# A change to a kernel

A Trainium2 kernel in raw Bass. Each change is traced through the code before it is run; then its result is given, and at the end why.

## The inputs

From the reference program:

~~~python
kernel_name = 'mk_vit_tower_d1_tok_img256_94b556'
~~~

The reference program's inputs, by name, type and shape:

~~~text
x: float32 [8, 3, 512, 512]
L0_tok_Wp: float32 [768, 256]
L0_tok_bp: float32 [256]
L0_tok_W1: float32 [2, 256]
L0_tok_b1: float32 [256]
L0_tok_W2: float32 [256, 256]
L0_tok_b2: float32 [256]
L0_attn_ln_gamma: float32 [256]
L0_attn_ln_beta: float32 [256]
L0_attn_W_qkv: float32 [768, 256]
L0_attn_W_gate: float32 [256, 256]
L0_attn_b_gate: float32 [256]
L0_attn_W_final: float32 [256, 256]
L0_attn_b_final: float32 [256]
L0_ffn_W1: float32 [256, 1024]
L0_ffn_b1: float32 [1024]
L0_ffn_Wg: float32 [1024, 8]
L0_ffn_bg: float32 [8]
L0_ffn_Wd: float32 [8, 1024, 256]
L0_ffn_bd: float32 [8, 256]
~~~

## The kernel

This version passes the check below. Parts that the changes do not touch are left out, as marked.

~~~python
from contextlib import ExitStack
import concourse.bass as bass
from concourse import mybir
F32 = mybir.dt.float32
F32R = mybir.dt.float32r
I32 = mybir.dt.int32
ALU = mybir.AluOpType
ACT = mybir.ActivationFunctionType
AX_X = mybir.AxisListType.X
P = 128
IMAGES = 8
TOKENS = 1024
TILES = TOKENS // P
ALL_TILES = IMAGES * TILES
D = 256
DC = D // P
KC = 3 * 16 * 16 // P
HALF = TOKENS // 2
HEADS, HD = 8, 32
GROUPS = HEADS // 4
STEPS = HEADS * TILES
HID = 1024
HC = HID // P
EXPERTS = 8
SLOTS = ALL_TILES + EXPERTS
ROW = HID + D
RING = 6
STAGED = 2
BLK = 32
CB = HALF // BLK
WD_BUFFERS = 4
WD_PIECES = 2 * EXPERTS
G_STEPS = STEPS // GROUPS
PR = 8
SR = 2
O_BANK, SPARE = 4, 6
EPS = 1e-5
SCALE = float(HD) ** -0.5
def vit_layer_kernel(nc, x, w_patch, pos_in, pos_w1, pos_w2, pos_bias, ln_gamma, ln_beta, w_qk, w_v,
# ... lines 40 to 42 left out
    block_view = token_rows.rearrange("(b h j r) d -> b h r j d", b=IMAGES, h=2, r=BLK)
    rows_view = token_rows.rearrange("(b t p) d -> b p t d", b=IMAGES, t=TILES)
    out_rows = out.rearrange("b t d -> (b t) d")
    with ExitStack() as ctx:
        def sem(name):
            return ctx.enter_context(nc.semaphore(name))
        def tensor(stack, name, shape, dt=F32):
            return stack.enter_context(nc.sbuf_tensor(name, shape, dt))
        ps = ctx.enter_context(nc.psum_tensor("ps", [P, 8, 512], F32))
        ident = tensor(ctx, "ident", [P, P])
        wf1 = tensor(ctx, "wf1", [P, 2, DC, HID], F32R)
# ... lines 54 to 60 left out
        tid = tensor(ctx, "tid", [P, ALL_TILES])
        col = tensor(ctx, "col", [P, P])
        sa = ExitStack()
        wp = tensor(sa, "wp", [P, KC, D])
        wqk = tensor(sa, "wqk", [P, DC, 2 * D])
        wv = tensor(sa, "wv", [P, DC, D])
        wg = tensor(sa, "wg", [P, DC, D])
        wfin = tensor(sa, "wfin", [P, DC, D])
        wr = tensor(sa, "wr", [P, HC, 32])
        posb = tensor(sa, "posb", [P, TILES, D])
        vecs = tensor(sa, "vecs", [P, 3, DC])
        gamma, beta, bgate = vecs[:, 0, :], vecs[:, 1, :], vecs[:, 2, :]
        hbgate = tensor(sa, "hbgate", [P, DC])
        bfin = tensor(sa, "bfin", [P, D])
        pick = tensor(sa, "pick", [P, EXPERTS])
        xt = tensor(sa, "xt", [P, 2, KC, P])
# ... lines 77 to 83 stand in the diff
        v = tensor(sa, "v", [P, TILES, D])
        vs = tensor(sa, "vs", [P, 2, 4, HD])
        bst = tensor(sa, "bst", [P, 3, TILES, 6])
        mv = tensor(sa, "mv", [P, 3, TILES, 2])
        rstd = tensor(sa, "rstd", [P, 3, TILES])
        vare = tensor(sa, "vare", [P, 3, TILES])
        half_neg = tensor(sa, "half_neg", [P, 2, TILES])
# ... lines 91 to 97 stand in the diff
        pr = tensor(turned, "pr", [P, PR, TOKENS])
        turned.close()
        rear = ExitStack()
        nt_high = tensor(rear, "nt_high", [P, DC, TOKENS], F32R)
        nt_low = tensor(rear, "nt_low", [P, DC, TOKENS], F32R)
        staged_b = tensor(rear, "staged_b", [P, CB, 4, BLK])
        ht = tensor(rear, "ht", [P, HC, HALF])
        rear.close()
        lt = xt[:].rearrange("p a k n -> p (a k n)")[:, 0:HALF]
        staged = (staged_b, staged_a)
        posin = pr[0:3, 0, :]
        posw1 = pr[0:3, 1, 0:D]
        sa.close()
        sc = ExitStack()
        slot_prob = tensor(sc, "slot_prob", [P, SLOTS])
        slot_from = tensor(sc, "slot_from", [P, SLOTS], I32)
        slot_to = tensor(sc, "slot_to", [P, SLOTS], I32)
        slot_expert = tensor(sc, "slot_expert", [P, SLOTS], I32)
        wd = tensor(sc, "wd", [P, 2, EXPERTS, HC, D], F32R)
        bd = tensor(sc, "bd", [P, EXPERTS, D], F32R)
        sb = ExitStack()
        wd_raw = tensor(sb, "wd_raw", [P, WD_BUFFERS, HC // 2, D])
# ... lines 120 to 126 left out
        oh = tensor(sb, "oh", [P, ALL_TILES, EXPERTS])
        tot = tensor(sb, "tot", [P, ALL_TILES, EXPERTS])
        run = tensor(sb, "run", [P, ALL_TILES, EXPERTS])
        red = tensor(sb, "red", [P, 4, ALL_TILES])
        onesf = tensor(sb, "onesf", [P, ALL_TILES])
        cnt_i = tensor(sb, "cnt_i", [P, 2, EXPERTS], I32)
        cnt = tensor(sb, "cnt", [P, 3, EXPERTS])
        slot_f = tensor(sb, "slot_f", [P, 2, SLOTS])
        place_f = tensor(sb, "place_f", [P, ALL_TILES])
        low_i = tensor(sb, "low_i", [P, ALL_TILES], I32)
        bd_raw = tensor(sb, "bd_raw", [EXPERTS, D])
        bd_parts = tensor(sb, "bd_parts", [EXPERTS, 2, D], F32R)
        sb.close()
        hg = tensor(sc, "hg", [P, 2, 2, HC, P], F32R)
        rows = tensor(sc, "rows", [P, RING, ROW])
        sc.close()
# ... lines 143 to 149 stand in the diff
                     "wf1_high hu_done row_out0 row_out1 bd_zero row_in0 row_in1 row_in2 row_in3 "
                     "row_in4 row_in5 gt_mm hg_high hg_low y_mm y_ready y_out0 y_out1 slots_in").split():
            S[name] = sem(name)
        def both(name):
            return S[name + "0"], S[name + "1"]
        x_in = both("x_in")
        stacked = [[S[f"stack{g}{hh}"] for hh in range(4)] for g in range(GROUPS)]
        qk_parts = qk[:].rearrange("p w a t -> p (w a) t")
        STACK = ((0, 3, 2), (1, 3, 1), (0, 4, 3))
        y_out = both("y_out")
        row_in = [S[f"row_in{i}"] for i in range(RING)]
        row_out = [S[f"row_out{i}"] for i in range(STAGED)]
        wd_in = [S[f"wd_in{i}"] for i in range(WD_BUFFERS)]
# ... lines 163 to 170 stand in the diff
        N_CONSTS, N_EARLY = 12, 7
        def wait(eng, name, value):
            if not isinstance(value, int) or value > 0:
                eng.wait_ge(S[name] if isinstance(name, str) else name, value)
        def hold(eng, name, value):
            if not isinstance(value, int):
                value = eng.to_reg(value)
                eng.wait_ge(S["setup"], 1)
            wait(eng, name, value)
        def over_images(eng, body):
            for b in range(IMAGES):
                body(b, b % 2, b > 0, b < IMAGES - 1)
        def over_pairs(eng, count, body):
            body(0)
            with eng.Fori(1, count) as j:
# ... lines 186 to 194 stand in the diff
        NORM_AT = {2 + t: t for t in range(TILES)}
        SCALE_AT = {4 * i + 4: i for i in range(15) if i != 7}
        WEIGH_AT = {k: [(i, j) for i in range(15) if i != 7 for j in range(4)
                        if k == min(4 * i + 5 + j // 2 * 2, (i // TILES + 1) * G_STEPS - 1)] for k in range(STEPS)}
        assert max(EMBED_AT) < G_STEPS and max(LOW0_AT) < STEPS
        block = ctx.enter_context(nc.Block())
        @block.sync
        def _(sp):
            for dst, src in ((posin, pos_in), (posw1, pos_w1)):
                sp.dma_start(dst, src).then_inc(S["pos_in0"], 16)
            for t in range(2):
                sp.dma_start(xt[:, t], x[0, t]).then_inc(x_in[t], 16)
            for t in range(2, TILES):
                sp.dma_start(x_first[:, t - 2], x[0, t]).then_inc(S[f"x_first{t // 2 - 1}"], 16)
            for dst, src in ((vecs[:, 0, :], ln_gamma), (vecs[:, 1, :], ln_beta), (vecs[:, 2, :], b_gate),
                             (ident[:], identity), (wqk[:], w_qk), (wv[:], w_v), (wg[:], w_gate)):
# ... lines 211 to 221 left out
            def store_hidden(b, u):
                hf, kg = u // 2, u % 2
                hold(sp, "hu_done", b * 16 + 4 * u + 4)
                for i in range(P // BLK):
                    at_col = kg * HALF + i * P
# ... lines 227 to 229 left out
            def load_stack(b, g):
                hold(sp, "qk_lo", b * 8 + 4 * (g + 1))
                hold(sp, "score_mm", b * STEPS + g * G_STEPS)
# ... lines 233 to 237 left out
            def image(b, par, before, after):
                load_stack(b, 0)
                if after:
# ... lines 241 to 245 left out
                if before:
# ... lines 247 to 249 left out
            for u in range(4):
                store_hidden(IMAGES - 1, u)
            sp.wait_ge(S["lg_done"], 2 * IMAGES)
            sp.wait_ge(S["h_out"], 16 * IMAGES)
            for i in range(STAGED):
                sp.wait_ge(row_out[i], 16 * IMAGES * 8)
            sp.dma_start(bd_raw[:], b_down).then_inc(S["bd_raw_in"], 16)
            def load_down(j):
                for i in range(WD_BUFFERS):
                    hold(sp, "wd_low", j * WD_BUFFERS + i + 1 - WD_BUFFERS)
                    piece = w_down[j * WD_BUFFERS + i].rearrange("(i n) k d -> k n i d", n=BLK)
                    for k in range(P // BLK):
                        sp.dma_start(wd_raw[k * BLK:(k + 1) * BLK, i], piece[k]).then_inc(wd_in[i], 16)
# ... lines 263 to 272 left out
        def _(pool):
# ... lines 274 to 287 left out
            def front(b, par):
                root_1(b)
                h = hres[:, par]
                hold(pool, "a_ready", b + 1)
                nc.gpsimd.tensor_tensor(h, h, a[:], ALU.add).then_inc(S["h_sum"], 1)
                wait(pool, "h_sum", b + 1)
                nc.gpsimd.tensor_tensor(h, h, bfin[:, None, :].broadcast_to([P, TILES, D]), ALU.add
                                        ).then_inc(S["ha_ready"], 1)
            def store_rear(b, par):
                hold(pool, "fin_h", b * 4 + 4)
# ... lines 298 to 300 left out
            def image(b, par, before, after):
                if before:
                    root_3(b - 1)
                if before:
                    store_rear(b - 1, 1 - par)
                if after:
                    front(b + 1, 1 - par)
            over_images(pool, image)
            root_3(IMAGES - 1)
            store_rear(IMAGES - 1, (IMAGES - 1) % 2)
# ... lines 311 to 322 left out
            pool.wait_ge(S["h_out"], 16 * IMAGES)
            pool.wait_ge(S["bd_in"], 16 * 2 * EXPERTS)
            for i in range(STAGED):
                pool.wait_ge(row_out[i], 16 * IMAGES * 8)
# ... lines 327 to 344 left out
        def _(pe):
            mm = nc.tensor.matmul
            def spare(j):
                return ps[:, SPARE + j % 2, :]
            def position(t):
                o = ps[:, 4 + t // 2, (t % 2) * D:(t % 2 + 1) * D]
                for c in range(DC):
                    last = mm(o, posr[:, c, t * P:(t + 1) * P], posw2[:, c, :], start=(c == 0), stop=(c == DC - 1),
                              skip_group_check=True)
                last.then_inc(S["pos_mm2"], 1)
            def first_embed(t):
                if t < 2:
                    wait(pe, x_in[t], 16)
                elif t % 2 == 0:
                    wait(pe, f"x_first{t // 2 - 1}", 32)
                source = xt[:, t] if t < 2 else x_first[:, t - 2]
                for k in range(KC):
                    last = mm(ps[:, t // 2, (t % 2) * D:(t % 2 + 1) * D], source[:, k, :], wp[:, k, :],
                              start=(k == 0), stop=(k == KC - 1), skip_group_check=True)
                last.then_inc(S["emb_mm"], 1)
            pe.wait_ge(S["pos_in0"], 16 * 2)
            for c in range(DC):
                for hf in range(2):
                    mm(ps[:, 4 + 2 * c + hf, :], posw1[:, c * P:(c + 1) * P], posin[:, hf * HALF:(hf + 1) * HALF],
# ... lines 369 to 372 left out
            pe.wait_ge(S["pos_in1"], 16 * 2)
            pe.wait_ge(S["pos_relu"], 4)
            for t in range(4):
                position(2 * t)
                position(2 * t + 1)
                first_embed(t + 4)
            def embed(b, t, part):
                if part == 0:
                    wait(pe, x_in[t % 2], b * 64 - 32 + 16 * (t // 2))
                    if t >= 2:
                        wait(pe, "emb_h", b * TILES + t - 1)
                for k in range(2 * part, 2 * part + 2):
                    last = mm(spare(t)[:, 0:D], xt[:, t % 2, k, :], wp[:, k, :], start=(k == 0), stop=(k == KC - 1))
                if part == 2:
                    last.then_inc(S["emb_mm"], 1)
            def turn(b, j):
# ... lines 389 to 395 stand in the diff
                                               src[:, 4 * hf + t, c * P:(c + 1) * P], ident[:])
                last.then_inc(S["tr_mm"], 1)
            def project(b, g, j, c):
                hf, w = j // 2, j % 2
                if j >= 2 and c == 0:
                    wait(pe, "qk_lo", b * 8 + 4 * g + j - 1)
                last = mm(spare(j), wqk[:, c, w * D + g * P:w * D + (g + 1) * P],
                          nt[:, c, hf * HALF:(hf + 1) * HALF], start=(c == 0), stop=(c == DC - 1))
                if c == DC - 1:
                    last.then_inc(S["qk_mm"], 1)
            def score(b, k):
                g, i, hh = k // G_STEPS, (k % G_STEPS) // 4, k % 4
                if k % G_STEPS < 4:
                    wait(pe, stacked[g][hh], (b + 1) * 3 * 16)
                if k >= SR:
                    wait(pe, "exp_done", b * STEPS + k - SR + 1)
                for j in range(2):
                    last = mm(ps[:, 2 * (k % SR) + j, :], stq[:, hh, i * P:(i + 1) * P],
                              stk[:, hh, j * 512:(j + 1) * 512], start=True, stop=True)
                last.then_inc(S["score_mm"], 1)
            def weigh(b, gi, j):
# ... lines 417 to 420 left out
                        wait(pe, "og_ready", b * 4 + 2 * (gi // TILES))
                for hh in range(4):
                    last = mm(ps[32 * hh:32 * hh + 32, O_BANK + j // 2, (j % 2) * D:(j % 2 + 1) * D], vs[:, gi % 2, hh, :],
                              pr[:, (4 * gi + hh) % PR, j * D:(j + 1) * D],
                              start=(i == 0 and j % 2 == 0), stop=(i == TILES - 1), skip_group_check=True)
                if j == 3:
                    last.then_inc(S["pv_mm"], 1)
            def values(b, g, h):
                if g == 0:
                    wait(pe, "qk_lo", b * 8 + 3 + h)
                else:
                    wait(pe, "v_read", b * 4 + h + 1)
                for t in range(4):
                    for c in range(DC):
                        last = mm(spare(h)[:, t * P:(t + 1) * P], nt[:, c, (4 * h + t) * P:(4 * h + t + 1) * P],
# ... lines 436 to 444 stand in the diff
                wait(pe, "og_ready", b * 4 + 4)
# ... lines 446 to 458 stand in the diff
                wait(pe, "xn_ready", b + 1)
                for j in range(4):
                    hf, c = j // 2, j % 2
                    if j % 2 == 0:
                        wait(pe, "exp_done", exps - 1 + j // 2)
                    for t in range(4):
                        last = nc.tensor.transpose(ps[:, j, t * P:(t + 1) * P],
                                                   n[:, 4 * hf + t, c * P:(c + 1) * P], ident[:])
                    last.then_inc(S["xt_mm"], 1)
            def hidden(b, hf, k, bank):
                half = slice(hf * HALF, (hf + 1) * HALF)
                for c in range(DC):
                    w_high, w_low = wf1[:, 0, c, k * P:(k + 1) * P], wf1[:, 1, c, k * P:(k + 1) * P]
                    mm(spare(bank), w_high, nt_high[:, c, half], start=(c == 0), stop=False)
                    mm(spare(bank), w_high, nt_low[:, c, half], start=False, stop=False)
                    last = mm(spare(bank), w_low, nt_high[:, c, half], start=False, stop=(c == DC - 1))
                last.then_inc(S["ff_mm"], 1)
            def partial_logits(b, hf, bank):
                wait(pe, "ff_act", b * 16 + 8 * hf + 8)
                for k in range(HC):
                    cg = 32 * (k % 4)
                    last = mm(spare(bank)[cg:cg + 32, :], wr[:, k, :], ht[:, k, :], start=(k < 4), stop=(k >= 4))
                last.then_inc(S["lg_mm"], 1)
            def turn_logits(b, hf, bank):
                wait(pe, "lt_ready", b * 2 + hf + 1)
                for t in range(4):
                    last = mm(spare(bank)[:, t * EXPERTS:(t + 1) * EXPERTS], lt[:, t * P:(t + 1) * P], pick[:],
                              start=True, stop=True)
                last.then_inc(S["lg2_mm"], 1)
            def router(b):
                for k in range(HC):
                    if k == 0:
                        wait(pe, "xt_read", b * 4 + 4)
                    if k >= 2:
                        wait(pe, "ff_act", b * 16 + k - 1)
                    hidden(b, 0, k, k)
                partial_logits(b, 0, 0)
                hidden(b, 1, 0, 1)
                turn_logits(b, 0, 0)
                for k in range(1, HC):
                    if k == 2:
                        wait(pe, "lg_done", b * 2 + 1)
                    else:
                        wait(pe, "ff_act", b * 16 + 8 + (k - 1 if k > 2 else 1))
                    hidden(b, 1, k, 1 if k == 1 else k)
            def front_start(b):
# ... lines 505 to 511 stand in the diff
                for h in range(2):
                    values(b, 0, h)
            pe.wait_ge(S["early"], 16 * N_EARLY)
            front_start(0)
            pe.wait_ge(S["consts"], 16 * N_CONSTS)
            def image(b, par, before, after):
                values(b, 1, 0)
                if before:
                    for j in range(4):
                        weigh(b - 1, 15, j)
# ... lines 522 to 540 stand in the diff
                            weigh(b, 7, j)
                        if before:
                            router(b - 1)
                    score(b, k)
                    if before and k == G_STEPS + 1:
                        partial_logits(b - 1, 1, 0)
                    if before and k == G_STEPS + 2:
                        turn_logits(b - 1, 1, 1)
# ... lines 549 to 574 stand in the diff
                    for gi, j in WEIGH_AT[k]:
                        weigh(b, gi, j)
            over_images(pe, image)
            for j in range(4):
                weigh(IMAGES - 1, 15, j)
            final(IMAGES - 1)
            pe.wait_ge(S["fin_h"], IMAGES * 4)
            norm_turn(IMAGES - 1, IMAGES * STEPS)
            router(IMAGES - 1)
            partial_logits(IMAGES - 1, 1, 0)
            turn_logits(IMAGES - 1, 1, 1)
            pe.wait_ge(S["r_oh"], 1)
            oh_flat = oh[:].rearrange("p t e -> p (t e)")
            mm(ps[:, 0, :], up[:], oh_flat, start=True, stop=True)
            mm(ps[:, 1, :], ones[:].bitcast(F32), oh_flat, start=True, stop=True).then_inc(S["r_mm"], 1)
            def sort(j, first, last):
                for i in range(2):
                    wait(pe, "val_ready", j * 2 + i + 1)
                    for t in range(8):
                        done = mm(ps[:, 2, 0:2 * SLOTS], row_hot[:, i, t, :], slot_val[:, i, t],
                                  start=(first and i == 0 and t == 0), stop=(last and i == 1 and t == 7),
# ... lines 596 to 604 left out
            def turn_rows(s):
                for c in range(2):
# ... lines 607 to 609 left out
                    for q in range(4):
                        last = nc.tensor.transpose(ps[:, 2 * (s % 2) + c, q * P:(q + 1) * P],
                                                   rows[:, s % RING, (4 * c + q) * P:(4 * c + q + 1) * P], ident[:])
                    last.then_inc(S["gt_mm"], 1)
            def expert_rows(s):
                wait(pe, "y_ready", s - 1)
                e = pe.value_load(slot_expert[0:1, s:s + 1], min_val=0, max_val=EXPERTS - 1)
                o = ps[:, 4 + s % 2, 0:D]
                for k in range(HC):
                    if k % 4 == 0:
                        wait(pe, "hg_low", 2 * s + k // 4 + 1)
                    for h_part, w_part in ((0, 0), (0, 1), (1, 0)):
                        mm(o, hg[:, s % 2, h_part, k, :], wd[:, w_part, bass.ds(e, 1), k, :],
                           start=(k == 0 and h_part == w_part), stop=False)
                mm(o, ones[:], bd[:, bass.ds(e, 1), :], start=False, stop=True).then_inc(S["y_mm"], 1)
            turn_rows(0)
            pe.wait_ge(S["wd_low"], WD_PIECES)
            for s in range(SLOTS):
                if s + 1 < SLOTS:
                    turn_rows(s + 1)
                expert_rows(s)
        @block.scalar
        def _(act):
            actv = nc.scalar.activation
            def spare(j):
                return ps[:, SPARE + j % 2, :]
            nc.scalar.dma_start(wp[:], w_patch).then_inc(S["wp_in"], 16)
            nc.scalar.dma_start(posw2, pos_w2).then_inc(S["pos_in1"], 16)
            nc.scalar.dma_start(posbias, pos_bias[None, :, :].broadcast_to([P, 2, D])).then_inc(S["pos_in1"], 16)
            for j in range(4):
                act.wait_ge(S["pos_mm"], j + 1)
                actv(posr[:, j // 2, (j % 2) * HALF:(j % 2 + 1) * HALF], ps[:, 4 + j, :], ACT.Relu).then_inc(S["pos_relu"], 1)
            act.wait_ge(S["early"], 16 * N_EARLY)
# ... lines 643 to 653 stand in the diff
                if j == 0:
                    for hh in range(4):
                        if g == 0:
                            wait(act, stacked[1][hh], b * 3 * 16)
                        else:
# ... lines 659 to 667 stand in the diff
                wait(act, "vs_ready", b * 16 - 8 * (1 - g))
                actv(v[:, 4 * h:4 * h + 4, g * P:(g + 1) * P], spare(h).rearrange("p (t d) -> p t d", t=4), ACT.Identity,
                     scale=0.5).then_inc(S["v_read"], 1)
            def router(b):
                for j in range(4):
                    wait(act, "xt_mm", b * 4 + j + 1)
                    actv(nt_high[:, j % 2, (j // 2) * HALF:(j // 2 + 1) * HALF], ps[:, j, :], ACT.Identity).then_inc(S["xt_high"], 1)
                for hf in range(2):
                    for k in range(HC):
                        bank = 1 if hf == 1 and k == 0 else k
                        wait(act, "ff_mm", b * 16 + 8 * hf + k + 1)
                        if hf == 1:
# ... lines 680 to 686 stand in the diff
            for h in range(2):
                valued(0, 0, h)
            act.wait_ge(S["consts"], 16 * N_CONSTS)
            actv(wf1[:, 0], wf1_in, ACT.Identity).then_inc(S["wf1_high"], 1)
# ... lines 691 to 701 stand in the diff
                    if before and k == G_STEPS + 2:
                        wait(act, "lg2_mm", b * 2)
                    if before and k == G_STEPS + 2:
                        wait(act, row_out[0], b * 8 * 16)
                    if before and k == G_STEPS + 4:
                        wait(act, "lg_mm", b * 2)
                        wait(act, "hu_done", b * 16)
                    if k >= PR:
                        wait(act, "pv_mm", b * 16 + (k - PR) // 4 + 1)
# ... lines 711 to 720 stand in the diff
                        high(b + 1, 0, QK0_AT[k][0])
                    if after and k in VALUE_AT:
                        valued(b + 1, 0, VALUE_AT[k])
            over_images(act, image)
            router(IMAGES - 1)
            act.wait_ge(S["r_exp"], 1)
            actv(ee[:], ee[:], ACT.Exp).then_inc(S["r_exp"], 1)
            act.wait_ge(S["bd_raw_in"], 16)
            actv(bd_parts[:, 0], bd_raw[:], ACT.Identity).then_inc(S["bd_high"], 1)
            def high_down(j):
                for i in range(WD_BUFFERS):
                    wait(act, wd_in[i], (j + 1) * 16 * (P // BLK))
                    actv(wd_piece(0, j * WD_BUFFERS + i), wd_raw[:, i], ACT.Identity).then_inc(S["wd_high"], 1)
            over_pairs(act, WD_PIECES // WD_BUFFERS, high_down)
            act.wait_ge(S["wd_low"], WD_PIECES)
            for s in range(SLOTS):
                for c in range(2):
# ... lines 738 to 740 left out
                    actv(hg[:, s % 2, 0, 4 * c:4 * c + 4, :].rearrange("p k n -> p (k n)"),
                         ps[:, 2 * (s % 2) + c, :], ACT.Identity).then_inc(S["hg_high"], 1)
        @block.vector
        def _(dve):
            V = nc.vector
            def spare(j):
                return ps[:, SPARE + j % 2, :]
            V.memset(ones[:].bitcast(F32), 1.0).then_inc(S["setup"], 1)
            dve.wait_ge(S["pos_in1"], 16 * 2)
            V.tensor_tensor(posbias[:, 0], posbias[:, 0], posbias[:, 1], ALU.add).then_inc(S["pos_sum"], 1)
            dve.wait_ge(S["early"], 16 * N_EARLY)
            V.tensor_scalar(hbgate[:], bgate, 0.5, None, ALU.mult).then_inc(S["setup"], 1)
            def stats(src, b, ln):
                for t in range(TILES):
                    last = V.bn_stats(bst[:, ln - 1, t, :], src[:, t, :])
                last.then_inc(S[f"stats{ln}"], 1)
                aggregate(b, ln)
            def aggregate(b, ln):
                hold(dve, f"stats{ln}", b + 1)
                for t in range(TILES):
                    last = V.bn_aggr(mv[:, ln - 1, t, :], bst[:, ln - 1, t, :])
                last.then_inc(S[f"var{ln}"], 1)
            def normalise(dst, src, b, ln, done):
                hold(dve, "rstd1", b + 1)
                for t in range(TILES):
                    last = V.tensor_scalar(dst[:, t, :], src[:, t, :], mv[:, 0, t, 0:1], rstd[:, ln - 1, t:t + 1],
                                           ALU.subtract, ALU.mult)
                last.then_inc(S[done], 1)
            def embedded(b, par, t):
                wait(dve, "emb_mm", b * TILES + (t + 1 if b else t // 2 * 2 + 2))
                if t == 0:
                    wait(dve, "h_out", b * 16 - 16)
                source = spare(t)[:, 0:D] if b else ps[:, t // 2, (t % 2) * D:(t % 2 + 1) * D]
                V.tensor_tensor(hres[:, par, t, :], source, posb[:, t, :], ALU.add).then_inc(S["emb_h"], 1)
            def norm_1(b, par):
                wait(dve, "emb_h", b * TILES + TILES)
                stats(hres[:, par], b, 1)
            def norm_2(b, par, before):
                if before:
# ... lines 780 to 785 stand in the diff
                V.scalar_tensor_tensor(
                    qk[:, w, 1, hf * HALF:(hf + 1) * HALF], spare(j), SCALE if w == 0 else 1.0,
                    qk[:, w, 0, hf * HALF:(hf + 1) * HALF].bitcast(F32), ALU.mult, ALU.subtract
                ).then_inc(S["qk_lo"], 1)
            def scale_v(b, gi):
                g, i = gi // TILES, gi % TILES
                col = (4 * gi) % 16
                wait(dve, "exp_done", b * STEPS + 4 * gi + 4)
                V.reciprocal(rinv[:, gi % 2, :], rsum[:, col:col + 4]).then_inc(S["rinv_done"], 1)
                wait(dve, "rinv_done", b * 16 + gi + 1)
                wait(dve, "pv_mm", b * 16 + gi - 1)
                V.tensor_tensor(vs[:, gi % 2], v[:, i, g * P:(g + 1) * P].rearrange("p (a d) -> p a d", a=4),
# ... lines 798 to 806 stand in the diff
                h = hres[:, par].rearrange("p t d -> p (t d)")
                wait(dve, "ha_ready", b + 1)
                for j in range(4):
                    wait(dve, "fin_mm", b * 4 + j + 1)
                    V.tensor_tensor(h[:, j * 512:(j + 1) * 512], h[:, j * 512:(j + 1) * 512], spare(j), ALU.add
                                    ).then_inc(S["fin_h"], 1)
            def stats_3(b, par):
                wait(dve, "fin_h", b * 4 + 4)
                stats(hres[:, par], b, 3)
            def norm_3(b, par, t):
                if t == 0:
                    wait(dve, "tr_mm", b * 8 + 16 if not isinstance(b, int) or b < IMAGES - 1 else b * 8 + 8)
                    hold(dve, "rstd3", b + 1)
                last = V.tensor_scalar(n[:, t, :], hres[:, par, t, :], mv[:, 2, t, 0:1], rstd[:, 2, t:t + 1],
                                       ALU.subtract, ALU.mult)
                if t == TILES - 1:
                    last.then_inc(S["xn_ready"], 1)
            def low_norm(b):
                for j in range(4):
                    piece = slice((j // 2) * HALF, (j // 2 + 1) * HALF)
                    wait(dve, "xt_high", b * 4 + j + 1)
                    V.tensor_tensor(nt_low[:, j % 2, piece], ps[:, j, :], nt_high[:, j % 2, piece].bitcast(F32), ALU.subtract
# ... lines 829 to 836 left out
            def logit_sums(b, hf):
# ... lines 838 to 840 left out
                V.tensor_copy(lt, spare(0)).then_inc(S["lt_ready"], 1)
            def keep_logits(b, hf):
                wait(dve, "lg2_mm", b * 2 + hf + 1)
                V.tensor_copy(logits[:, bass.ds(b * TILES + 4 * hf, 4), :],
                              spare(hf)[:, 0:4 * EXPERTS].rearrange("p (t e) -> p t e", e=EXPERTS)
                              ).then_inc(S["lg_done"], 1)
            dve.wait_ge(S["pos_sum"], 1)
            dve.wait_ge(S["setup"], 2)
            for t in range(TILES):
                if t % 2 == 0:
                    wait(dve, "pos_mm2", t + 2)
                    V.tensor_tensor(posb[:, t:t + 2, :], ps[:, 4 + t // 2, :].rearrange("p (t d) -> p t d", t=2),
                                    posbias[:, 0, None, :].broadcast_to([P, 2, D]), ALU.add).then_inc(S["pos_done"], 1)
                    wait(dve, "pos_done", t // 2 + 1)
                embedded(0, 0, t)
                if t >= 1:
                    wait(dve, "emb_h", t)
                    V.bn_stats(bst[:, 0, t - 1, :], hres[:, 0, t - 1, :])
            wait(dve, "emb_h", TILES)
# ... lines 860 to 865 stand in the diff
            V.tensor_tensor(wf1[:, 1], wf1_in, wf1[:, 0].bitcast(F32), ALU.subtract).then_inc(S["setup"], 1)
            def image(b, par, before, after):
                if before:
                    scale_v(b - 1, 15)
                    gated(b - 1, 1)
                    added(b - 1, 1 - par)
                    stats_3(b - 1, 1 - par)
                for k in range(STEPS):
                    if k == G_STEPS:
                        scale_v(b, 7)
                        if before:
                            low_norm(b - 1)
                        if after:
                            norm_1(b + 1, 1 - par)
                        if before:
                            for c in range(4):
                                block_turn(b - 1, 0, c)
                        if before:
# ... lines 884 to 887 left out
                        if after:
                            norm_2(b + 1, 1 - par, before)
                        gated(b, 0)
                        if before:
                            for c in range(HC):
                                block_turn(b - 1, 1, c)
                    wait(dve, "score_mm", b * STEPS + k + 1)
                    V.reduce_max(nmax[:, k % 16:k % 16 + 1],
                                 ps[:, 2 * (k % SR):2 * (k % SR) + 2, :].rearrange("p a n -> p (a n)"),
                                 AX_X, negate=True).then_inc(S["max_done"], 1)
                    if before and k == G_STEPS + 1:
                        logit_sums(b - 1, 1)
                    if before and k == G_STEPS + 2:
                        keep_logits(b - 1, 1)
                    if k in SCALE_AT:
                        scale_v(b, SCALE_AT[k])
                    if before and k in NORM_AT:
# ... lines 905 to 910 stand in the diff
                        low(b + 1, 0, LOW0_AT[k])
            over_images(dve, image)
            last_b, last_par = IMAGES - 1, (IMAGES - 1) % 2
            scale_v(last_b, 15)
            gated(last_b, 1)
            added(last_b, last_par)
            stats_3(last_b, last_par)
            for t in range(TILES):
                norm_3(last_b, last_par, t)
            low_norm(last_b)
            for hf in range(2):
                for c in range(HC):
                    block_turn(last_b, hf, c)
                logit_sums(last_b, hf)
                keep_logits(last_b, hf)
# ... lines 926 to 931 left out
            dve.wait_ge(S["lg_done"], 2 * IMAGES)
            dve.wait_ge(S["h_out"], 16 * IMAGES)
            for i in range(STAGED):
                dve.wait_ge(row_out[i], 16 * IMAGES * 8)
# ... lines 936 to 998 left out
            def expert_sum(s):
                stream = rows[:, s % RING, HID:ROW]
                wait(dve, "y_mm", s + 1)
                V.scalar_tensor_tensor(stream, ps[:, 4 + s % 2, 0:D], slot_prob[:, s:s + 1], stream,
# ... lines 1003 to 1008 left out
def kernel(**inputs):
# ... lines 1010 to 1016 left out
    x = a["x"].reshape(IMAGES, 3, 32, 16, 32, 16).transpose(0, 1, 3, 5, 2, 4).reshape(IMAGES, KC, P, TILES, P)
# ... lines 1018 to 1020 left out
    pos_in = np.stack([np.repeat(grid, 32), np.tile(grid, 32), np.ones(TOKENS, f32)])
# ... lines 1022 to 1026 left out
    arrays = {
# ... lines 1028 to 1033 left out
        "ln_gamma": c(a["L0_attn_ln_gamma"].reshape(DC, P).T),
        "ln_beta": c(a["L0_attn_ln_beta"].reshape(DC, P).T),
        "w_qk": chunked(w_qkv[:, :2 * D]),
        "w_v": chunked(w_qkv[:, 2 * D:]),
        "w_gate": chunked(a["L0_attn_W_gate"].T),
        "b_gate": c(a["L0_attn_b_gate"].reshape(DC, P).T),
# ... lines 1040 to 1045 left out
        "w_down": c(a["L0_ffn_Wd"].reshape(WD_PIECES, HC // 2, P, D).transpose(0, 2, 1, 3)),
# ... lines 1047 to 1057 left out
    aps.append(nc.dram_tensor("out", (IMAGES, TOKENS, D), F32, kind="ExternalOutput").ap())
# ... lines 1059 to 1061 left out
~~~

## The check

Each version is built for the chip and then run in the instruction-level simulator with its race detector on. The run must end, and the outputs must be finite and agree with the reference within bounds. A version can fail by a data race, a semaphore race, a deadlock, NaN or inf, wrong values, a read of memory that it has not written, or a refusal by the build. The simulator fills memory that was never written with NaN and refuses most reads of bytes that still belong to an earlier tile.

## Change 1, to the kernel above

~~~diff
--- before.py
+++ after.py
@@ -77,7 +77,7 @@
         hres = tensor(sa, "hres", [P, 2, TILES, D])
         a = tensor(sa, "a", [P, TILES, D])
         n = tensor(sa, "n", [P, TILES, D])
-        at = tensor(sa, "at", [P, DC, TOKENS])
+        ga = tensor(sa, "ga", [P, 2, DC, TOKENS])
         qk = tensor(sa, "qk", [P, 2, 2, TOKENS], F32R)
         st = tensor(sa, "st", [96, 2, 4, TOKENS], F32R)
         stq, stk = st[:, 0], st[:, 1]
@@ -91,7 +91,6 @@
         nmax = tensor(sa, "nmax", [P, 16])
         rsum = tensor(sa, "rsum", [P, 16])
         rinv = tensor(sa, "rinv", [P, 2, 4])
-        gate = tensor(sa, "gate", [P, DC, TOKENS])
         staged_a = tensor(sa, "staged_a", [P, CB, 4, BLK])
         turned = ExitStack()
         nt = tensor(turned, "nt", [P, DC, TOKENS])
@@ -143,7 +142,7 @@
         S = {}
         for name in ("consts early setup pos_in0 pos_in1 x_first0 x_first1 x_first2 wp_in pos_mm pos_relu pos_mm2 pos_sum pos_done x_in0 x_in1 emb_mm emb_h "
                      "stats1 stats3 var1 var3 eps1 eps3 rstd1 rstd3 pow_ready "
-                     "a_ready n_ready xn_ready tr_mm tr_read h_sum ha_ready qk_mm qk_hi qk_lo v_mm v_read "
+                     "a_ready n_ready xn_ready tr_mm trn_read tra_read h_sum ha_ready qk_mm qk_hi qk_lo v_mm v_read "
                      "g_mm g_tanh stack00 stack01 stack02 stack03 stack10 stack11 stack12 stack13 score_mm max_done exp_done rinv_done vs_ready "
                      "pv_mm og_ready fin_mm fin_h h_out xt_mm xt_high xt_read ff_mm ff_act lg_mm lt_ready "
                      "lg2_mm lg_done bd_raw_in bd_high bd_low bd_in wd_in0 wd_in1 wd_in2 wd_in3 wd_high wd_low chain r_exp r_oh r_mm slots_ready hot_ready val_ready sort_mm "
@@ -163,8 +162,8 @@
         def wd_piece(part, m):
             return wd[:, part].rearrange("p e k d -> p (e k) d")[:, bass.ds(m * (HC // 2), HC // 2), :]
         posr = nt
-        posw2 = at[:, 0, 0:DC * D].rearrange("p (c d) -> p c d", c=DC)
-        posbias = at[:, 1, 0:2 * D].rearrange("p (a d) -> p a d", a=2)
+        posw2 = ga[:, 0, 0, 0:DC * D].rearrange("p (c d) -> p c d", c=DC)
+        posbias = ga[:, 0, 1, 0:2 * D].rearrange("p (a d) -> p a d", a=2)
         x_first = pr[:, 2:7].rearrange("p a n -> p (a n)")[:, 0:(TILES - 2) * KC * P].rearrange(
             "p (t k n) -> p t k n", t=TILES - 2, k=KC)
         wf1_in = hres[:, 1].rearrange("p (c t) d -> p c (t d)", c=DC)
@@ -186,9 +185,10 @@
                 body(j)
         QK1_AT = {m: divmod(m, 2) for m in range(8)}
         EMBED_AT = {8 + m: divmod(m, 3) for m in range(24)}
-        GATE_AT = {G_STEPS + 3 + m: divmod(m, 2) for m in range(4)}
-        TURN_AT = {G_STEPS + 7 + j: j for j in range(8)}
-        QK0_AT = {G_STEPS + 17 + 3 * j + c: (j, c) for j in range(4) for c in range(2)}
+        TURN_AT = {G_STEPS + 3 + j: j for j in range(8)}
+        GATE_AT = {G_STEPS + 11 + 5 * hf + 2 * c2 + c: (hf, c2, c) for hf in range(2) for c2 in range(2) for c in range(DC)}
+        TANH_AT = {G_STEPS + 14 + 5 * hf + c2: (hf, c2) for hf in range(2) for c2 in range(2)}
+        QK0_AT = {G_STEPS + 21 + 2 * j + c: (j, c) for j in range(4) for c in range(2)}
         LOW1_AT = {k + 2: j for k, (j, c) in QK1_AT.items() if c == 1}
         LOW0_AT = {k + 2: j for k, (j, c) in QK0_AT.items() if c == 1}
         VALUE_AT = {G_STEPS + 29: 0, G_STEPS + 31: 1}
@@ -389,7 +389,7 @@
                 hf, w = j // 4, j % 4
                 wait(pe, ("n_ready", "a_ready")[w // 2], b + 1)
                 if j >= 2:
-                    wait(pe, "tr_read", b * 8 + j - 1)
+                    wait(pe, ("tra_read", "trn_read")[w // 2], b * 4 + (j - 2) // 4 * 2 + j % 2 + 1)
                 src, c = (n, a)[w // 2], w % 2
                 for t in range(4):
                     last = nc.tensor.transpose(spare(j)[:, t * P:(t + 1) * P],
@@ -436,9 +436,13 @@
                                   wv[:, c, g * P:(g + 1) * P], start=(c == 0), stop=(c == DC - 1),
                                   skip_group_check=True)
                 last.then_inc(S["v_mm"], 1)
-            def gates(b, c2, hf, c):
-                last = mm(spare(hf), wg[:, c, c2 * P:(c2 + 1) * P],
-                          at[:, c, hf * HALF:(hf + 1) * HALF], start=(c == 0), stop=(c == DC - 1))
+            def gates(b, hf, c2, c):
+                if c == 0 and c2 == 0:
+                    wait(pe, "tra_read", b * 4 + 2 * hf + 2)
+                if c == 0 and hf == 1:
+                    wait(pe, "g_tanh", b * 4 + c2 + 1)
+                last = mm(spare(c2), wg[:, c, c2 * P:(c2 + 1) * P],
+                          ga[:, b % 2, c, hf * HALF:(hf + 1) * HALF], start=(c == 0), stop=(c == DC - 1))
                 if c == DC - 1:
                     last.then_inc(S["g_mm"], 1)
             def final(b):
@@ -446,13 +450,13 @@
                 for j in range(4):
                     if j >= 2:
                         wait(pe, "fin_h", b * 4 + j - 1)
-                    elif isinstance(b, int) and b == IMAGES - 1:
-                        wait(pe, "g_tanh", b * 4 + 3 + j)
+                    elif b == IMAGES - 1:
+                        wait(pe, "lg_done", b * 2)
                     else:
                         wait(pe, "v_read", b * 4 + 7 + j)
                     for t in range(2):
                         for c in range(DC):
-                            last = mm(spare(j)[:, t * D:(t + 1) * D], gate[:, c, (2 * j + t) * P:(2 * j + t + 1) * P],
+                            last = mm(spare(j)[:, t * D:(t + 1) * D], ga[:, b % 2, c, (2 * j + t) * P:(2 * j + t + 1) * P],
                                       wfin[:, c, :], start=(c == 0), stop=(c == DC - 1), skip_group_check=True)
                     last.then_inc(S["fin_mm"], 1)
             def norm_turn(b, exps):
@@ -505,7 +509,8 @@
                 wait(pe, "pos_done", 4)
                 for j in range(8):
                     turn(b, j)
-                wait(pe, "tr_read", b * 8 + 8)
+                wait(pe, "trn_read", b * 4 + 4)
+                wait(pe, "tra_read", b * 4 + 4)
                 for j in range(4):
                     for c in range(DC):
                         project(b, 0, j, c)
@@ -522,19 +527,17 @@
                 values(b, 1, 1)
                 if before:
                     final(b - 1)
-                for j in range(2):
-                    if before:
-                        wait(pe, "fin_h", b * 4 - 1 + j)
-                    else:
-                        wait(pe, "v_read", b * 4 + 3 + j)
-                    for c in range(DC):
-                        gates(b, 0, j, c)
                 for k in range(STEPS):
                     if k == G_STEPS:
                         if after:
                             wait(pe, "emb_h", (b + 1) * TILES + TILES)
                         else:
                             wait(pe, "qk_lo", b * 8 + 8)
+                        if not before:
+                            for hf in range(2):
+                                for c2 in range(2):
+                                    for c in range(DC):
+                                        gates(b, hf, c2, c)
                         if before:
                             norm_turn(b - 1, b * STEPS + G_STEPS)
                         for j in range(4):
@@ -549,26 +552,29 @@
                     if k in QK1_AT:
                         j, c = QK1_AT[k]
                         if j < 2 and c == 0:
-                            wait(pe, "g_tanh", b * 4 + 1 + j)
+                            if before:
+                                wait(pe, "fin_h", b * 4 - 1 + j)
+                            else:
+                                wait(pe, "v_read", b * 4 + 3 + j)
                         project(b, 1, j, c)
                     if after and k in EMBED_AT:
                         t, part = EMBED_AT[k]
                         if t < 2 and part == 0:
                             wait(pe, "qk_lo", b * 8 + 7 + t)
                         embed(b + 1, t, part)
-                    if k in GATE_AT:
-                        hf, c = GATE_AT[k]
-                        if before and hf == 0 and c == 0:
-                            wait(pe, "lg_done", b * 2)
-                        gates(b, 1, hf, c)
                     if after and k in TURN_AT:
-                        if TURN_AT[k] < 2:
-                            wait(pe, "g_tanh", b * 4 + 3 + TURN_AT[k])
+                        if TURN_AT[k] == 0:
+                            if before:
+                                wait(pe, "lg_done", b * 2)
+                            else:
+                                wait(pe, "g_tanh", b * 4 + 4)
                         turn(b + 1, TURN_AT[k])
+                    if after and k in GATE_AT:
+                        gates(b + 1, *GATE_AT[k])
                     if after and k in QK0_AT:
                         j, c = QK0_AT[k]
-                        if j == 0 and c == 0:
-                            wait(pe, "tr_read", b * 8 + 16)
+                        if j < 2 and c == 0:
+                            wait(pe, "g_tanh", b * 4 + 7 + j)
                         project(b + 1, 0, j, c)
                     if after and k in VALUE_AT:
                         values(b + 1, 0, VALUE_AT[k])
@@ -643,11 +649,8 @@
             def turned(b, j):
                 hf, w = j // 4, j % 4
                 wait(act, "tr_mm", b * 8 + j + 1)
-                if w < 2:
-                    actv(nt[:, w, hf * HALF:(hf + 1) * HALF], spare(j), ACT.Identity,
-                         bias=beta[:, w:w + 1], scale=gamma[:, w:w + 1]).then_inc(S["tr_read"], 1)
-                else:
-                    actv(at[:, w - 2, hf * HALF:(hf + 1) * HALF], spare(j), ACT.Identity).then_inc(S["tr_read"], 1)
+                actv(nt[:, w, hf * HALF:(hf + 1) * HALF], spare(j), ACT.Identity,
+                     bias=beta[:, w:w + 1], scale=gamma[:, w:w + 1]).then_inc(S["trn_read"], 1)
             def high(b, g, j):
                 hf, w = j // 2, j % 2
                 wait(act, "qk_mm", b * 8 + 4 * g + j + 1)
@@ -659,9 +662,9 @@
                             wait(act, stacked[0][hh], (b + 1) * 3 * 16)
                 actv(qk[:, w, 0, hf * HALF:(hf + 1) * HALF], spare(j), ACT.Identity,
                      scale=(SCALE if w == 0 else 1.0)).then_inc(S["qk_hi"], 1)
-            def gated_tanh(b, c, hf):
-                wait(act, "g_mm", b * 4 + 2 * c + hf + 1)
-                actv(gate[:, c, hf * HALF:(hf + 1) * HALF], spare(hf), ACT.Tanh,
+            def gated_tanh(b, hf, c):
+                wait(act, "g_mm", b * 4 + 2 * hf + 2)
+                actv(ga[:, b % 2, c, hf * HALF:(hf + 1) * HALF], spare(c), ACT.Tanh,
                      bias=hbgate[:, c:c + 1], scale=0.5).then_inc(S["g_tanh"], 1)
             def valued(b, g, h):
                 wait(act, "v_mm", b * 4 + 2 * g + h + 1)
@@ -680,7 +683,7 @@
                             wait(act, "lg_mm", b * 2 + 1)
                         wait(act, "hu_done", b * 16 + 8 * hf + k - 7)
                         actv(ht[:, k, :], spare(bank), ACT.Gelu, bias=bf1[:, k:k + 1]).then_inc(S["ff_act"], 1)
-            for j in range(8):
+            for j in (0, 1, 4, 5):
                 turned(0, j)
             for j in range(4):
                 high(0, 0, j)
@@ -691,11 +694,11 @@
             def image(b, par, before, after):
                 for h in range(2):
                     valued(b, 1, h)
-                if before:
-                    wait(act, "fin_mm", b * 4)
-                for hf in range(2):
-                    gated_tanh(b, 0, hf)
                 for k in range(STEPS):
+                    if k == G_STEPS and not before:
+                        for hf in range(2):
+                            for c2 in range(2):
+                                gated_tanh(b, hf, c2)
                     if k == G_STEPS and before:
                         router(b - 1)
                     wait(act, "max_done", b * STEPS + k + 1)
@@ -711,10 +714,10 @@
                     actv(pr[:, k % PR, :], ps[:, 2 * (k % SR):2 * (k % SR) + 2, :].rearrange("p a n -> p (a n)"),
                          ACT.Exp, bias=nmax[:, k % 16:k % 16 + 1], accum_out=rsum[:, k % 16:k % 16 + 1]
                          ).then_inc(S["exp_done"], 1)
-                    if after and k in TURN_AT:
+                    if after and k in TURN_AT and TURN_AT[k] % 4 < 2:
                         turned(b + 1, TURN_AT[k])
-                    if k in GATE_AT and GATE_AT[k][1] == 1:
-                        gated_tanh(b, 1, GATE_AT[k][0])
+                    if after and k in TANH_AT:
+                        gated_tanh(b + 1, *TANH_AT[k])
                     if k in QK1_AT and QK1_AT[k][1] == 1:
                         high(b, 1, QK1_AT[k][0])
                     if after and k in QK0_AT and QK0_AT[k][1] == 1:
@@ -780,6 +783,10 @@
                     wait(dve, "xt_mm", b * 4 - 4)
                 normalise(n, hres[:, par], b, 2, "n_ready")
                 normalise(a, hres[:, par], b, 1, "a_ready")
+            def turned_a(b, j):
+                hf, w = j // 4, j % 4 - 2
+                wait(dve, "tr_mm", b * 8 + j + 1)
+                V.tensor_copy(ga[:, b % 2, w, hf * HALF:(hf + 1) * HALF], spare(j)).then_inc(S["tra_read"], 1)
             def low(b, g, j):
                 hf, w = j // 2, j % 2
                 wait(dve, "qk_hi", b * 8 + 4 * g + j + 1)
@@ -798,9 +805,9 @@
                                 rinv[:, gi % 2, :, None].broadcast_to([P, 4, HD]), ALU.mult).then_inc(S["vs_ready"], 1)
             def gated(b, g):
                 wait(dve, "pv_mm", b * 16 + 8 * (g + 1))
-                wait(dve, "g_tanh", b * 4 + 2 * (g + 1))
+                wait(dve, "g_tanh", b * 4 + 4)
                 for j in range(2):
-                    piece = gate[:, g, j * 512:(j + 1) * 512]
+                    piece = ga[:, b % 2, g, j * 512:(j + 1) * 512]
                     V.scalar_tensor_tensor(piece, piece, 1.0, ps[:, O_BANK + j, :], ALU.add, ALU.mult
                                            ).then_inc(S["og_ready"], 1)
             def added(b, par):
@@ -860,6 +867,8 @@
             V.bn_stats(bst[:, 0, TILES - 1, :], hres[:, 0, TILES - 1, :]).then_inc(S["stats1"], 1)
             aggregate(0, 1)
             norm_2(0, 0, False)
+            for j in (2, 3, 6, 7):
+                turned_a(0, j)
             for j in range(4):
                 low(0, 0, j)
             dve.wait_ge(S["wf1_high"], 1)
@@ -905,6 +914,8 @@
                         norm_3(b - 1, 1 - par, NORM_AT[k])
                     if k in LOW1_AT:
                         low(b, 1, LOW1_AT[k])
+                    if after and k in TURN_AT and TURN_AT[k] % 4 >= 2:
+                        turned_a(b + 1, TURN_AT[k])
                     if after and k in EMBED_AT and EMBED_AT[k][1] == 2:
                         embedded(b + 1, 1 - par, EMBED_AT[k][0])
                     if after and k in LOW0_AT:
~~~

### Trace

1. The diff, hunk by hunk.
- `at` and `gate` (each [P, DC, TOKENS]) become one `ga` [P, 2, DC, TOKENS]; `posw2` and `posbias` move into `ga[:, 0]`.
- `tr_read` splits into `trn_read` and `tra_read`.
- `GATE_AT`, `TURN_AT`, `QK0_AT` move and `TANH_AT` is new. With `G_STEPS` = 32, turns sit at k = 35..42, gates at 43..46 and 48..51, tanh at 46, 47, 51, 52, and QK0 at 53..60.
- PE `turn`, `gates`, `final`, `front_start` and `image` get new waits; gates for image b+1 now run inside image b, and image 0 runs its own at k = 32.
- ACT `turned` keeps only w < 2; `gated_tanh` takes (hf, c) and writes in place in `ga`.
- DVE gains `turned_a`, copying banks `spare(j)` (6 + j % 2) into `ga`; `gated` reads `ga` and waits `g_tanh` b*4+4.

2. Space. `at` and `gate` are 8 KiB per partition each and `ga` is 16 KiB, so the total is unchanged.

3. Early aliases. `posw2` is read by PE in `position`, and `posbias` by DVE when it forms `posb`. The first writer of these bytes afterwards is `turned_a(0, 2)`, behind `wait(dve, "tr_mm", b * 8 + j + 1)`, whose matmuls follow `position` on PE. DVE itself is the other reader, and the `pos_done` increment and wait already follow that read. Closed.

4. Reuse of `ga` in place. Does tanh overwrite aᵀ before both c2 groups have read it? `gates` increments `g_mm` in the order (hf 0, c2 0), (0,1), (1,0), (1,1), and `gated_tanh` waits `b * 4 + 2 * hf + 2`, both c2 groups of that half. For b = 1, hf = 0 that is 6, the second group of image 1. Closed. Across images, `turned_a(b+1)` writes the half last used by image b-1. Its reader `final(b-1)` ended with `fin_mm` = 4b, which `added(b-1)` on DVE waited for at the start of image b. Closed.

5. `turn` counts. `trn_read` rises for j = 0, 1, 4, 5 and `tra_read` for j = 2, 3, 6, 7. The wait value is `b * 4 + (j - 2) // 4 * 2 + j % 2 + 1`:
- j = 2 waits trn +1 (j = 0);
- j = 4 waits tra +1 (j = 2);
- j = 6 waits trn +3 (j = 4);
- j = 7 waits trn +4 (j = 5).
Each names the previous reader of its bank, so turns among themselves are ordered.

6. Image 0 gates at k = 32. PE waits `emb_h` = 16, so the embeds have left both spare banks. `front_start` waited `tra_read` 4. ACT reaches the four `gated_tanh` after exp 31, which needs nothing from PE past k = 32. `gates` with hf = 1 waits `g_tanh` 1 and 2, which ACT gives after `g_mm` 2. DVE at k = 32 waits `g_tanh` 4 in `gated`. No cycle appears.

7. Bank handover from turns to gates inside image b. `gates(b+1, 0, 0, 0)` at k = 43 writes `spare(0)`, bank 6. The previous content of bank 6 is turn j = 6, issued at k = 41 and read by DVE `turned_a(b+1, 6)`, which raises `tra_read` to (b+1)*4+3. The wait is `wait(pe, "tra_read", b * 4 + 2 * hf + 2)`, for this call (b+1)*4+2. That is met by j = 3, at k = 38. Does another line order j = 6's read before this matmul?

8. Candidates, with b = 0.
- Turn 7 at k = 42 waits `trn_read` 8: ACT's read of j = 5, no statement about DVE.
- `score(43)` waits `exp_done` = 42, meaning exp 41 has completed. Exp 41 follows `max_done` 42, the reduce_max at k = 41. On DVE, `turned_a` at k = 41 stands after that reduce_max, so nothing of it is covered. Reduce_max 42, which follows `turned_a(1, 6)`, is needed only for exp 42, hence only for `score(44)`.
- `weigh` entries: i = 9 falls at k = 41 and 43, fed by `scale_v` 9 on DVE at k = 40. The next `scale_v` is at k = 44. The waits of lines 417-420 are left out; the printed scale schedule supplies no DVE event between them, and at k = 43 `weigh` follows the gates.
- Embeds ended at k = 31, and the `lg_done`/`g_tanh` wait stands only at the first turn.
No printed line orders the read before the write.

9. Is this only a formal gap? `turned_a(1, 6)` waits `tr_mm` 15, given by PE at k = 41. After that PE needs only exp 41 to go on to `score(43)` and the gate matmul. The DVE copy runs beside exp 41 and may finish sooner, but no semaphore requires it. The Trainium skill's PSUM page says that the hardware does not arbitrate a TensorE write against a VectorE read of one bank and quadrant; it raises a collision and the read data can be wrong. All four quadrants are touched on both sides.

10. The second bank. `gates(b+1, 0, 1, 0)` at k = 45 writes `spare(1)`, with no wait when c2 = 1 and hf = 0. Its reader is `turned_a(b+1, 7)`, on DVE at k = 42. `score(45)` needs exp 43, which needs reduce_max 43, behind `turned_a` 7 in DVE's FIFO. That orders bank 7, so only bank 6 is exposed.

11. Remaining places. At hf = 1, `tra_read` +4 and `g_tanh` b*4+c2+1 cover data and banks. QK0 j < 2 waits `g_tanh` (b+1)*4+3+j, the hf 1 reader of that bank. QK1 j < 2 waits `fin_h` 4b-1+j, the reader of `final` j = 2, 3. LOW0 ends at k = 62, inside `STEPS` = 64, and VALUE at 61 waits `qk_lo` +3, given at k = 60. These close.

12. Weighing. No deadlock, space fault or unwritten read turned up. One access pair, the DVE copy out of bank 6 for j = 6 against the first gate matmul, has no order in images 0 to 6 because the wait counts two of the four reads. Values probably survive on the simulated timing, so a race detector should be the first to object. The forecast is a data race on PSUM bank 6.

Verdict before the run: it fails with a data race (chance of passing: 10 in 100).

### Result

The version failed with a data race.

~~~text
PsumBankConflict: PSUM bank conflict (core 0): PE WRITE(ps) and the earlier DVE READ(ps) both use PSUM bank 6, partitions 0-31, and nothing orders them: the earlier instruction is DVE instruction #167 and engine PE is only synchronized with DVE instructions through #166.
Prior Instruction I-22237 : DVE TensorCopy wait:S[tr_mm]>=15 out=[dt.float32@ga_set+2560:[[4096, 128], [1, 512]]] in=[dt.float32@ps_set+3072:[[4096, 128], [1, 512]]]  update:S[tra_read]++1
Current Instruction I-2136 :  PE Matmult wait:S[tra_read]>=6 out=[dt.float32@ps_set+3072:[[4096, 128], [1, 512]]] in=[dt.float32@ga_set+2048:[[4096, 128], [1, 512]], dt.float32@wg_set:[[512, 128], [1, 128]]] start_tensor_calc=True stop_tensor_calc=False tile_size=(128, 128) tile_position=(0, 0) 
~~~

## Trying a fix

Steps 7 and 8 found it: DVE #167 is `turned_a(1, 6)`, waiting `tr_mm` 15 and raising `tra_read` to 7, while `gates(1, 0, 0, 0)` waits only for 6. That wait must count all four copies, which also covers bank 7 directly.

~~~diff
--- before.py
+++ after.py
@@ -439,5 +439,5 @@
             def gates(b, hf, c2, c):
                 if c == 0 and c2 == 0:
-                    wait(pe, "tra_read", b * 4 + 2 * hf + 2)
+                    wait(pe, "tra_read", b * 4 + 4)
                 if c == 0 and hf == 1:
                     wait(pe, "g_tanh", b * 4 + c2 + 1)
~~~

With the full count, the copies of turns 6 and 7 both precede the first gate matmul. `turned_a(b + 1, 7)` stands on DVE at k = 42 behind `reduce_max` 42, which needs only `score(42)`, issued earlier, so the longer wait closes no cycle. Image 0 has its four copies from the start. Space is unchanged. The remaining risk is a later image, whose router and gate order the first run never reached. Chance of passing: 84 in 100.

The patched version passed the check.

The run confirms that counting all four copies orders the DVE read before the gate matmul, and that no second fault shows in the later images; the patched version was not run on a chip. The fault is cured. The wait need not have counted all four copies: for bank 6 a count of three would do, and step 10 derives an order for bank 7 without it. So the patch gives up any overlap of the first gate matmul with the copy of turn 7. At hf = 1 the wait is now already met.

## Why change 1 failed

The waits before a matmul have two things to guard: the operand that the matmul reads and the bank that it overwrites. At hf = 0 the count in `gates` covered only the operand, one half of `ga`, while all eight turns are issued before the first gate. Before the change the gates of an image ran ahead of the turns for the next, and the work that followed the turns, `project` for QK0, waited `tr_read` at `b * 8 + 16`, all eight reads of both banks. The split into two semaphores and the new order lost that. The Trainium skill's PSUM page says that the chip does not arbitrate a TensorE write against a VectorE read in one bank and quadrant, so an overlap there raises an error and may corrupt the copy.

The trace in hindsight. Steps 7 and 8 decided it, and they hold. Step 8 rests in part on left-out lines of `weigh`, which it names, and leans there on the printed scale schedule; the message settles that nothing there orders the pair.

To carry over. When a matmul is moved so that it overwrites a PSUM bank that another engine reads, check that its own wait or an order already in force before it covers the last reader of that bank, not only the copies that produced the operand.
